# A change to a kernel

A Trainium2 kernel in raw Bass. Each change is traced through the code before it is run; then its result is given, and at the end why.

## The inputs

The reference program's inputs, by name, type and shape:

~~~text
x: float32 [16, 128, 128]
cond_1024: float32 [16, 128]
fside_BxSx3_0: float32 [16, 128, 3]
L0_cond_norm1_w: float32 [128]
L0_cond_qkv_w: float32 [384, 128]
L0_cond_q_norm_w: float32 [8]
L0_cond_k_norm_w: float32 [8]
L0_cond_proj_w: float32 [128, 128]
L0_cond_proj_b: float32 [128]
L0_cond_norm2_w: float32 [128]
L0_cond_w1: float32 [341, 128]
L0_cond_w3: float32 [341, 128]
L0_cond_w2: float32 [128, 341]
L0_cond_ada_w: float32 [768, 128]
L0_cond_ada_b: float32 [768]
L1_cond_norm_g: float32 [128]
L1_cond_norm_b: float32 [128]
L1_cond_Wq: float32 [128, 128]
L1_cond_bq: float32 [128]
L1_cond_Wk: float32 [128, 128]
L1_cond_bk: float32 [128]
L1_cond_Wv: float32 [128, 128]
L1_cond_bv: float32 [128]
L1_cond_emb_W: float32 [128, 256]
L1_cond_emb_b: float32 [256]
L1_cond_sn_g: float32 [128]
L1_cond_sn_b: float32 [128]
L1_cond_out_W: float32 [128, 128]
L1_cond_out_b: float32 [128]
~~~

## The kernel

This version passes the check below. Parts that the changes do not touch are left out, as marked.

~~~python
import math
import numpy as np
import concourse.bass as bass
from concourse import mybir
from concourse.alu_op_type import AluOpType as ALU
from contextlib import ExitStack
F32 = mybir.dt.float32
BF16 = mybir.dt.bfloat16
I32 = mybir.dt.int32
ACT = mybir.ActivationFunctionType
X_AXIS = mybir.AxisListType.X
B, T, D = 16, 128, 128
H = 16
DH = D // H
ROPE = DH // 6 * 6
AXES = ROPE // 2
FFN = int(2 * (4 * D) / 3)
FC = -(-FFN // 128)
LAST = FFN - (FC - 1) * 128
# ... lines 20 to 25 left out
NC = 4
VSTEP = 32
VSIDE = 272
VCOLS = 544
# ... lines 30 to 36 stand in the diff
TWO_PI_C = 2 * math.pi - TWO_PI_A - TWO_PI_B
PI_BELOW = 3.1415925
A1, S1, A2, S2, A3, S3, NMOD = range(7)
# ... lines 40 to 46 stand in the diff
C_UNITS = U + UNIT - 1
CD_STEPS = C_UNITS + 9
JOIN, DRAIN, JOINED = 2, U - 2, U - 2
def is_seq(b):
    return not isinstance(b, int) or 0 <= b < B
def wait(eng, sem, value):
    if not isinstance(value, int) or value > 0:
        eng.wait_ge(sem, value)
# ... lines 55 to 62 left out
def c_rows(u):
    first = UNIT * u if u < U - 1 else UNIT * (U - 1) + u - (U - 1)
    return slice(first, first + c_size(u))
def dit_then_linear_attention(nc, x, cond, pos, norm1_w, qkv_w, q_norm_w, k_norm_w, proj_w, proj_b,
# ... lines 67 to 69 left out
    with ctx:
        def sb(name, shape, dt=F32):
            return ctx.enter_context(nc.sbuf_tensor(name, shape, dt))
        def sem(name):
            return ctx.enter_context(nc.semaphore(name))
# ... lines 75 to 86 left out
        qkw = sb("qkw", [128, 2, DH])
# ... lines 88 to 90 left out
        w1_n = sb("w1_n", [128, FC, D])
        w3_n = sb("w3_n", [128, FC, D])
        w2_n = sb("w2_n", [128, FC * 128])
# ... lines 94 to 100 left out
        w1T = sb("w1T", [128, FC * 128])
        w3T = sb("w3T", [128, FC * 128])
        w2T = sb("w2T", [128, FC, D])
# ... lines 104 to 114 left out
        minus_half = sb("minus_half", [128, MID_B])
# ... lines 116 to 132 left out
        def many(name, count, *shape):
            return [sb(f"{name}{p}", [128, *shape]) for p in range(count)]
        xs = many("xs", NXS, D)
        hT = many("hT", 2, T)
# ... lines 137 to 148 stand in the diff
        qkpad = many("qkpad", NKB, 2, H, PADDED)
        kBD = many("kBD", NKB, 2, 2, T)
        qTs = many("qTs", 2, 2, T)
        qTm = many("qTm", 2, 2, T)
        probs = many("probs", NC, 2, 2, T)
        vpad = many("vpad", NVP, VCOLS)
        oT4 = sb("oT4", [128, 2 * T])
        warm = sb("warm", [128, 512], BF16)
        rsum = sb("rsum", [128, H])
        o = sb("o", [128, H, DH])
# ... lines 159 to 170 left out
        th = [sb(f"th{c}", [128, UNIT * T]) for c in range(FC)]
        yg = [sb(f"yg{c}", [128, UNIT * T]) for c in range(FC)]
        ff = [[sb(f"ff{p}_{c}", [128, UNIT * T]) for c in range(FC)] for p in range(2)]
# ... lines 174 to 187 left out
        qmax = two("qmax", UNIT, H)
        qs = two("qs", UNIT, H, DH)
        qe = two("qe", UNIT, H, DH)
        qsum = sb("qsum", [128, UNIT, H])
        qrec = two("qrec", UNIT, H)
# ... lines 193 to 207 left out
        bank = [ctx.enter_context(nc.psum_tensor(f"bank{i}", [128, 512], F32)) for i in range(8)]
        S_BANK, E_BANK, T_BANK, P_BANK, O_BANK, W_BANK = (0, 1), (2, 3), 4, 5, 6, 7
# ... lines 210 to 224 left out
        consts = sem("consts")
# ... lines 226 to 232 left out
        h_newton = sem("h_newton")
# ... lines 234 to 242 left out
        s_xsT = sem("s_xsT")
        s_hT = sem("s_hT")
        s_qkv = sem("s_qkv")
        s_sq = sem("s_sq")
# ... lines 247 to 252 stand in the diff
        s_r1 = sem("s_r1")
        s_ad = sem("s_ad")
        s_nm = sem("s_nm")
        s_tq = sem("s_tq")
# ... lines 257 to 329 left out
        d_xsT = sem("d_xsT")
        d_hT = sem("d_hT")
        d_th = sem("d_th")
        d_hs = sem("d_hs")
# ... lines 334 to 346 stand in the diff
        def heads(tile):
            return tile.rearrange("p (s h) d -> p s h d", s=2)
        def table(b, kind):
            return rope[:, b, 2 * DH * kind:2 * DH * (kind + 1)].rearrange("p (s d) -> p s d", s=2)
        def rope_part(eng, q, s, sm):
            own, other = s * DH, 2 * DH + s * DH
            for k in range(2):
                w_own = qkw[:, s:s + 1, k:ROPE:2].to_broadcast([128, B, AXES])
                w_other = qkw[:, s:s + 1, 1 - k:ROPE:2].to_broadcast([128, B, AXES])
# ... lines 356 to 373 left out
        def pair(u):
            return slice(u * UNIT, (u + 1) * UNIT)
        def dyn_pair(u):
            return bass.ds(u * UNIT, UNIT)
        def flat(t_):
            return t_[:, :, :].rearrange("p u t -> p (u t)")
# ... lines 380 to 383 left out
        def blocks_gpsimd(g, start=None):
            q = nc.gpsimd
            def wide(t_, u):
                return t_[:, pair(u)].unsqueeze(2).to_broadcast([128, UNIT, D])
# ... lines 388 to 400 left out
            def rms1(u):
                cols = pair(u)
                g.wait_ge(s_sq1, UNIT * u + UNIT)
                q.tensor_scalar(ms1[:, cols], ms1[:, cols], 1.0, EPS0, ALU.mult, ALU.add).then_inc(b_ms, 1)
# ... lines 405 to 444 left out
            for t in c_range():
# ... lines 446 to 448 left out
                if is_part(u):
# ... lines 450 to 452 left out
                    q.tensor_tensor(qs[u % 2][:, 0:n, :, :], qvb[u % 2][:, 0:n, 0:D].rearrange("p u (h d) -> p u h d", d=DH),
                                    qmax[u % 2][:, 0:n, :].unsqueeze(3).to_broadcast([128, n, H, DH]), ALU.subtract).then_inc(c_qs, 1)
# ... lines 455 to 469 left out
        def blocks_scalar(a, start=None):
            q = nc.scalar
            def modulated(dst, u, p, src, shift, scale):
                for j in range(UNIT):
                    last = q.activation(dst[p][:, j, :], src[:, j * T:(j + 1) * T], ACT.Identity,
                                        bias=column(u, j, shift), scale=column(u, j, scale))
                return last
            def tanh(u, c):
                if is_unit(u):
                    a.wait_ge(b_gu, FC * u + c + 1)
                    wait(a, b_y, FC * (u - 1) + c + 1)
                    q.activation(th[c][:, :], gu_bank(u, c)[:, 0:UNIT * T], ACT.Tanh, scale=0.5).then_inc(b_th, 1)
            def b_first(t):
                tanh(t + 2, 0)
            def b_input(u):
                if is_unit(u):
# ... lines 486 to 488 left out
                    wait(a, b_gu, FC * (u - 1))
# ... lines 490 to 507 left out
            for t in c_range():
                u = t - 2
                if is_part(u):
                    a.wait_ge(c_nb, u + 1)
                    wait(a, c_kxTp, u - 1)
                    for j in range(c_size(u)):
                        last = q.activation(kx[u % 2][:, j, :], bank[K_BANK][:, j * T:(j + 1) * T], ACT.Exp,
                                            bias=knb[u % 2][:, j:j + 1])
# ... lines 516 to 533 left out
                if is_part(u):
# ... lines 535 to 537 left out
                    q.activation(qe[u % 2][:, 0:c_size(u), :, :].rearrange("p u h d -> p (u h d)"),
                                 qs[u % 2][:, 0:c_size(u), :, :].rearrange("p u h d -> p (u h d)"), ACT.Exp).then_inc(c_qe, 1)
                u = t - 5
                if is_part(u):
# ... lines 542 to 544 left out
                    for j in range(c_size(u)):
                        b = rows.start + j
                        last = q.activation(hT4[u % 2][:, j, :], bank[XD_BANK][:, j * T:(j + 1) * T], ACT.Identity,
                                            bias=mods[:, b, S3:S3 + 1], scale=mods[:, b, A3:A3 + 1])
                    last.then_inc(d_hT, 1)
                    a.wait_ge(d_hT, u + 1)
                    q.activation(th4[u % 2][:, 0:c_size(u) * T], flat(hT4[u % 2])[:, 0:c_size(u) * T], ACT.Tanh, scale=0.5).then_inc(d_th, 1)
# ... lines 552 to 557 left out
                if is_part(u) and u < DRAIN:
                    a.wait_ge(d_nmr, u + 1)
                    wait(a, d_xsT, u - 1)
                    for j in range(c_size(u)):
                        b = c_rows(u).start + j
                        last = q.activation(xs4[u % 2][:, j, :], y[:, b, :], ACT.Identity,
                                            bias=nmr3[:, b:b + 1], scale=rstd3[:, b:b + 1])
                    last.then_inc(d_xs, 1)
        def blocks_vector(v, start=None):
            q = nc.vector
            def gate_(u, c):
                if is_unit(u):
                    v.wait_ge(b_th, FC * u + c + 1)
                    q.scalar_tensor_tensor(yg[c][:, :], th[c][:, :], 1.0, gu_bank(u, c)[:, 0:UNIT * T], ALU.add,
                                           ALU.mult).then_inc(b_y, 1)
            def gated_(u, c):
                if is_unit(u):
                    v.wait_ge(b_y, FC * u + c + 1)
# ... lines 576 to 617 left out
            def c_step(t):
# ... lines 619 to 708 left out
                if is_part(u):
# ... lines 710 to 712 left out
                    q.tensor_tensor(y[:, c_rows(u), :].rearrange("p u (h d) -> p (u h) d", d=DH),
                                    bank[Y_BANK][:, 0:n * D].rearrange("p (g d) -> p g d", d=DH),
                                    qrec[u % 2][:, 0:n, :].rearrange("p u h -> p (u h)").unsqueeze(2).to_broadcast([128, n * H, DH]),
# ... lines 716 to 723 left out
        def blocks_tensor(e, start=None):
            q = nc.tensor
            def hold_clock(t, count):
                if t > C_UNITS:
                    e.wait_ge(warmed, 1)
                    for _ in range(count):
# ... lines 730 to 734 left out
            def hidden(u, c):
                if is_unit(u):
# ... lines 737 to 740 left out
                    elif u == 1:
                        if c == 1:
                            e.wait_ge(pv_v, V_DONE)
                        else:
                            e.wait_ge(b_ff, FC if c == 0 else FC + 1)
                    elif u == 2:
                        if c == 0:
                            e.wait_ge(b_ff, FC + 2)
                        else:
                            e.wait_ge(s_p, NC * B)
                    else:
                        e.wait_ge(b_ff, FC * (u - 1) + c + 1)
                    q.matmul(gu_bank(u, c)[:, 0:UNIT * T], w1T[:, c * 128:c * 128 + 128], flat(hT2[u % 2]), start=True, stop=True)
                    q.matmul(gu_bank(u, c)[:, UNIT * T:], w3T[:, c * 128:c * 128 + 128], flat(hT2[u % 2]), start=True,
                             stop=True).then_inc(b_gu, 1)
            def back(u, c):
                if is_unit(u):
                    e.wait_ge(b_ff, FC * u + c + 1)
# ... lines 759 to 762 left out
                    for j in range(UNIT):
                        last = q.matmul(bank[F_BANK[j]][:, 0:D], ff[u % 2][c][:, j * T:(j + 1) * T], w2T[:, c, :],
                                        start=c == 0, stop=c == FC - 1)
                    if c == FC - 1:
# ... lines 767 to 770 left out
            def b_input(u):
                if is_unit(u):
# ... lines 773 to 775 left out
                    elif u < 3:
                        e.wait_ge(b_ff, FC)
                    elif u == 3:
                        e.wait_ge(b_ff, 2 * FC)
# ... lines 780 to 820 left out
            def c_step(t):
                u = t - 3
                if is_part(u):
                    hold_clock(t, 2)
                    e.wait_ge(c_kxT, u + 1)
                    if u == 0:
                        e.wait_ge(b_ff, FC * U)
# ... lines 828 to 846 left out
                if is_part(u):
                    hold_clock(t, 2 if t < C_UNITS + 3 else 4)
                    e.wait_ge(d_hs, u + 1)
                    if u == 0:
                        e.wait_ge(pv_a, A_STYLE)
# ... lines 852 to 879 left out
                if is_part(u):
                    hold_clock(t, 4)
                    e.wait_ge(c_kx, u + 1)
                    if u == 0:
                        e.wait_ge(b_ff, FC * U)
# ... lines 885 to 895 left out
        def _(sp):
# ... lines 897 to 902 left out
            sp.dma_start(xin[:, MID_B:, :], x[MID_B:, :, :].rearrange("b t f -> t b f")).then_inc(ld_x, 16)
# ... lines 904 to 909 left out
            for w, wn in ((w1, w1_n), (w3, w3_n)):
                sp.dma_start(wn[:, 0:FC - 1, :], w[0:(FC - 1) * 128, :].rearrange("(c p) f -> p c f", p=128)).then_inc(ld_w, 16)
                sp.dma_start(wn[0:LAST, FC - 1, :], w[(FC - 1) * 128:FFN, :]).then_inc(ld_w, 16)
# ... lines 913 to 924 left out
            sp.wait_ge(pv_a, A_ROWS)
# ... lines 926 to 929 left out
            sp.wait_ge(pv_a, A_SQUARES)
# ... lines 931 to 936 left out
        def _(g):
            q = nc.gpsimd
            q.memset(ident[:, :], 0.0).then_inc(consts, 1)
            g.wait_ge(consts, 1)
            q.affine_select(out=ident[:, :], in_=ident[:, :], compare_op=ALU.not_equal, fill=1.0, base=0,
                            pattern=[[-1, 128]], channel_multiplier=1).then_inc(consts, 1)
            q.memset(ones[:, :], 1.0).then_inc(consts, 1)
            q.memset(minus_half[:, :], -0.5).then_inc(consts, 1)
            q.memset(w1_n[:, FC - 1, :], 0.0).then_inc(padded, 1)
            q.memset(w3_n[:, FC - 1, :], 0.0).then_inc(padded, 1)
            q.memset(w2_n[:, FFN:], 0.0).then_inc(padded, 1)
            q.memset(windows[:, :, :], 1.0)
            q.memset(blocks[:, :], 1.0)
            q.memset(share[:, :], 1.0 / 32)
# ... lines 951 to 968 stand in the diff
                for k in range(first, first + NVP // 2):
                    q.memset(vpad[k][:, :], 0.0).then_inc(seeded_g, 1)
                    g.wait_ge(seeded_g, 2 * k + 1)
# ... lines 972 to 974 left out
            def input_rstd(rows, ready):
                g.wait_ge(pv_v, ready)
                q.tensor_tensor(rstd_x[:, rows], ms[:, rows], minus_half[:, 0:rows.stop - rows.start], ALU.pow).then_inc(p_rstd, 1)
            input_rstd(slice(0, HEAD_B), V_MS)
            g.wait_ge(pv_v, V_QKW)
            for s in range(2):
                own, other = s * DH, 2 * DH + s * DH
                q.tensor_copy(rope[:, :, own + ROPE:own + DH],
                              qkw[:, s:s + 1, ROPE:DH].to_broadcast([128, B, DH - ROPE])).then_inc(pv_g, 1)
                q.memset(rope[:, :, other + ROPE:other + DH], 0.0).then_inc(pv_g, 1)
            values_seeded(NVP // 2)
            g.wait_ge(pv_a, A_SIN)
            rope_part(g, q, 1, pv_g)
            def input_normed(b):
                if not is_seq(b):
                    return
                if b == MID_B:
                    g.wait_ge(pv_a, A_SQUARES)
                    q.tensor_scalar(ms[:, MID_B:], ms[:, MID_B:], 1.0, EPS0, ALU.mult, ALU.add).then_inc(p_ms, 1)
                    g.wait_ge(p_ms, 1)
                    q.tensor_tensor(rstd_x[:, MID_B:], ms[:, MID_B:], minus_half[:, 0:B - MID_B], ALU.pow).then_inc(p_rstd, 1)
                    g.wait_ge(p_rstd, 3)
                    g.wait_ge(s_xs, MID_B)
# ... lines 998 to 1000 left out
            def turned_partner(b):
                if not is_seq(b):
                    return
                g.wait_ge(s_qk, b + 1)
                for k in range(2):
                    last = q.tensor_tensor(heads(partner[b % 2][:, :, :])[:, :, :, k::2], heads(qk[b % NQK][:, :, :])[:, :, :, 1 - k:ROPE:2],
                                           table(b, 1)[:, :, k:ROPE:2].unsqueeze(2).to_broadcast([128, 2, H, AXES]), ALU.mult)
                last.then_inc(s_pa, 1)
            def turned_own(b):
                if not is_seq(b):
# ... lines 1011 to 1014 left out
                q.tensor_tensor(heads(rot[b % 2][:, :, :]), heads(qk[b % NQK][:, :, :]),
                                table(b, 0).unsqueeze(2).to_broadcast([128, 2, H, DH]), ALU.mult).then_inc(s_r1, 1)
            def rsqrt_of_heads(b):
# ... lines 1018 to 1044 stand in the diff
                    return
                g.wait_ge(s_r1, b + 1)
                q.tensor_tensor(rot[b % 2][:, :, 0:ROPE], rot[b % 2][:, :, 0:ROPE], partner[b % 2][:, :, :],
                                ALU.add).then_inc(s_ad, 1)
            def normed(b):
                if not is_seq(b):
                    return
                if b == 1:
                    g.wait_ge(h_newton, EARLY_NEWT)
                else:
                    g.wait_ge(s_newton, NEWT * (b // 2))
# ... lines 1056 to 1059 left out
                q.tensor_tensor(qkpad[b % NKB][:, :, :, :].rearrange("p s h d -> p (s h) d")[:, :, 0:DH], rot[b % 2][:, :, :],
                                ny[b // 2 % 2][:, b % 2, :].unsqueeze(2).to_broadcast([128, 2 * H, DH]),
                                ALU.mult).then_inc(s_nm, 1)
            g.wait_ge(pv_g, N_ROPE)
            g.wait_ge(rope_v, N_ROPE_V)
# ... lines 1065 to 1075 stand in the diff
            rsqrt_of_heads(3)
            normed(2)
            turned_partner(3)
            turned_own(3)
# ... lines 1080 to 1083 left out
            def input_biased(b):
                if not is_seq(b):
                    return
                g.wait_ge(ld_gb1, 16)
                g.wait_ge(pv_a, A_SQUARES)
# ... lines 1089 to 1119 left out
        def _(a):
# ... lines 1121 to 1124 left out
            input_rows(slice(0, HEAD_B), ld_head)
            a.dma_start(posn[:, :].rearrange("p (b c) -> p b c", c=AXES), pos.rearrange("b t c -> t b c")).then_inc(ld_pos, 16)
            input_rows(slice(HEAD_B, MID_B), ld_mid)
            a.preload_act_table(ACT.Sin)
            a.wait_ge(ld_head, 16)
            q.activation(big[:, 0:HEAD_B, :], xin[:, 0:HEAD_B, :], ACT.Square).then_inc(pv_a, 1)
            a.wait_ge(pt, P_QKV)
            q.activation(qkvT[:, :], bank[3][:, 0:3 * D], ACT.Copy).then_inc(pv_a, 1)
            def first_modulations():
                a.wait_ge(pt, P_ADA)
                q.activation(adaT[:, 2 * D:6 * D], bank[2][:, :], ACT.Copy).then_inc(pv_a, 1)
# ... lines 1136 to 1142 left out
            def silu_input():
                a.wait_ge(pv_v, V_COND)
                q.activation(ctanh[:, :], condT[:, :], ACT.Tanh, scale=0.5).then_inc(pv_a, 1)
            def weights(made, src, dst, scale):
                a.wait_ge(pt, made)
                q.activation(dst, src, ACT.Copy, scale=scale).then_inc(pv_a, 1)
            def mod(b, col):
                return mods[:, b, col:col + 1]
            def exp(t, r, i):
                if not is_seq(t):
# ... lines 1153 to 1155 left out
                q.activation(probs[2 * r + i][:, :, :, :].rearrange("p f a t -> p (f a t)"), exp_bank(t, r, i)[:, :],
                             ACT.Exp, scale=SCALE).then_inc(s_p, 1)
            def spread_of(b):
                if not is_seq(b):
# ... lines 1160 to 1162 left out
                q.activation(squared[:, :], x1[:, b, :], ACT.Square, scale=D ** -0.5, accum_out=ms1[:, b:b + 1]).then_inc(s_sq1, 1)
            def modulated_input(b):
                if not is_seq(b):
                    return
                a.wait_ge(s_xsT, b + 1)
                wait(a, s_qkv, b - 1)
                q.activation(hT[b % 2][:, :], front_bank(b)[:, 0:T], ACT.Identity, bias=mod(b, S1), scale=mod(b, A1)).then_inc(s_hT, 1)
            def queries_and_max(b):
                if not is_seq(b):
                    return
                a.wait_ge(s_tp, b + 1)
# ... lines 1174 to 1179 stand in the diff
                a.wait_ge(s_qkv, b + 1)
                wait(a, s_ss, b - 1)
                q.activation(sq[b % 2][:, :, :].rearrange("p h d -> p (h d)"), front_bank(b)[:, 128:128 + 2 * D], ACT.Square).then_inc(s_sq, 1)
            def queries_keys(b):
                if not is_seq(b):
                    return
                wait(a, s_pa, b - NQK + 1)
                wait(a, s_r1, b - NQK + 1)
                q.activation(qk[b % NQK][:, :, :].rearrange("p h d -> p (h d)"), front_bank(b)[:, 128:128 + 2 * D], ACT.Copy).then_inc(s_qk, 1)
            def values(b):
                if not is_seq(b):
                    return
                wait(a, s_o, ROUNDS * (b - NVP + 1))
                if b < NVP:
                    a.wait_ge(seeded_g, 2 * b + 2)
                spread = vpad[b % NVP][:, :].rearrange("p (a c) -> p a c", a=2)[:, :, 0:8 * VSTEP].rearrange(
                    "p a (i c) -> p i a c", c=VSTEP)[:, :, :, 0:DH]
                q.activation(spread, front_bank(b)[:, 384:512].rearrange("p (i a d) -> p i a d", i=8, a=2), ACT.Copy).then_inc(s_v, 1)
            def attended(b):
                if not is_seq(b):
# ... lines 1200 to 1202 left out
                q.activation(oT[:, :], bank[P_BANK][:, 256:384], ACT.Copy).then_inc(s_oT, 1)
            def summed(b):
                if not is_seq(b):
# ... lines 1206 to 1209 left out
            def front(b):
                modulated_input(b)
                squares(b)
                queries_keys(b)
                values(b)
            def square_sums_of_rows():
                a.wait_ge(ld_x, 16)
                for b in range(MID_B, B):
                    q.activation(big[:, b, :], xin[:, b, :], ACT.Square, scale=D ** -0.5, accum_out=ms[:, b:b + 1]).then_inc(pv_a, 1)
            def input_normed(b):
# ... lines 1220 to 1222 left out
                q.activation(xs[b % NXS][:, :], xin[:, b, :], ACT.Identity, scale=rstd_x[:, b:b + 1]).then_inc(s_xs, 1)
            def keys_and_queries(b):
                a.wait_ge(s_tq, b + 1)
                a.wait_ge(masked, 2)
                for k in range(2):
                    q.activation(kBD[b % NKB][:, :, k, :], bank[T_BANK][:, 2 * T:4 * T].rearrange("p (f t) -> p f t", f=2),
                                 ACT.Identity, scale=pmask[:, k:k + 1])
                q.activation(qTs[b % 2][:, :, :].rearrange("p f t -> p (f t)"), bank[T_BANK][:, 0:2 * T], ACT.Identity,
                             scale=rowmask[:, 0:1]).then_inc(s_kq, 1)
            a.wait_ge(pv_v, V_MOD)
            modulated_input(0)
# ... lines 1234 to 1268 stand in the diff
            input_normed(6)
            input_normed(7)
            weights(P_W2, bank[P_BANK][:, 0:FC * 128], w2T[:, :, :].rearrange("p c f -> p (c f)"), 0.5)
            weights(P_W2, bank[P_BANK][:, FC * 128:FC * 128 + 128], projT[:, :], 1.0)
# ... lines 1273 to 1275 left out
            b_first, b_input, b_rest, tanh = blocks_scalar(a)
            for t in range(LAST_A):
                exp(t, 0, 1)
                exp(t, 0, 0)
# ... lines 1280 to 1286 stand in the diff
                if t == B - 3:
                    b_input(1)
                exp(t, 1, 0)
                exp(t, 1, 1)
# ... lines 1291 to 1301 left out
                squares(t + 6)
                queries_keys(t + 6)
                if t >= B:
                    b_rest(t - B)
# ... lines 1306 to 1311 stand in the diff
                    q.activation(nbb[:, :], ident[:, :], ACT.Identity, bias=par[:, R_NB:R_NB + 1], scale=0.0).then_inc(pv_a, 1)
                    q.activation(lin[:, :, :].rearrange("p c f -> p (c f)"), lin_n[:, :, :].rearrange("p c f -> p (c f)"), ACT.Identity,
                                 scale=par[:, R_NG:R_NG + 1]).then_inc(pv_a, 1)
            blocks_scalar(a, 2)
        @block.vector
        def _(v):
            q = nc.vector
            n = 0
            def count(ins):
                nonlocal n
                n += 1
                ins.then_inc(pv_v, 1)
            def did(ins):
                count(ins)
# ... lines 1326 to 1335 left out
            count(q.tensor_copy(par[:, 0:FIRST_ROWS], bank[0][:, 0:FIRST_ROWS]))
            count(q.tensor_copy(condT[:, :], bank[0][:, 32:32 + B]))
            assert n == V_COND
            v.wait_ge(pt, P_ADA1)
            count(q.tensor_copy(adaT[:, 0:2 * D], bank[1][:, 0:2 * D]))
            assert n == V_ADA1
            def mean_squares(rows, ready, done):
                v.wait_ge(pv_a, ready)
                did(q.tensor_reduce(ms[:, rows], big[:, rows, :], X_AXIS, ALU.add))
                did(q.tensor_scalar(ms[:, rows], ms[:, rows], 1.0 / D, EPS0, ALU.mult, ALU.add))
                assert n == done
# ... lines 1347 to 1349 left out
            mean_squares(slice(0, HEAD_B), A_SQUARE, V_MS)
            v.wait_ge(pt, P_MOD)
            did(q.tensor_tensor(modr[:, 0:2, :], bank[4][:, 0:2 * B].rearrange("p (c b) -> p c b", b=B),
                                par[:, R_ADA:R_ADA + 2].unsqueeze(2).to_broadcast([128, 2, B]), ALU.add))
# ... lines 1354 to 1360 stand in the diff
            did(q.tensor_scalar(turns[:, :], posn[:, :], 1.0 / (2 * math.pi), ROUND, ALU.mult, ALU.add))
            did(q.tensor_scalar(turns[:, :], turns[:, :], -ROUND, None, ALU.add))
            v.wait_ge(p_rstd, 1)
            input_normed(0)
# ... lines 1365 to 1369 left out
            count(q.tensor_scalar(r0, r0, PI_BELOW, -PI_BELOW, ALU.min, ALU.max))
# ... lines 1371 to 1375 left out
            def other_modulations():
                v.wait_ge(pt, P_PAR)
                count(q.tensor_copy(par[:, FIRST_ROWS:], bank[1][:, 64:64 + NROW - FIRST_ROWS]))
# ... lines 1379 to 1381 left out
            def gates():
                count(q.tensor_scalar(mods[:, :, A2], modr[:, 4, :], 1.0, par[:, R_N2:R_N2 + 1], ALU.add, ALU.mult))
                count(q.tensor_copy(mods[:, :, S2], modr[:, 3, :]))
                assert n == V_MODS
            def style():
                v.wait_ge(pv_a, A_TANH)
                count(q.scalar_tensor_tensor(csilu[:, :], ctanh[:, :], 1.0, condT[:, :], ALU.add, ALU.mult))
                assert n == V_CSILU
            def biases():
                v.wait_ge(pt, P_BIAS)
                count(q.tensor_copy(bias_qvo[:, :], bank[T_BANK][:, 0:3 * D]))
                count(q.tensor_tensor(bias_k[:, :], bank[T_BANK][:, 3 * D + 2 * B:3 * D + 2 * B + 1], par[:, R_BK:R_BK + 1], ALU.add))
                did(q.scalar_tensor_tensor(embr[:, :, :], bank[T_BANK][:, 3 * D:3 * D + 2 * B].rearrange("p (c b) -> p c b", b=B), 0.5,
                                           par[:, R_EB:R_EB + 2].unsqueeze(2).to_broadcast([128, 2, B]), ALU.mult, ALU.add))
                count(q.tensor_scalar(mods[:, :, A3], embr[:, 0, :], 1.0, par[:, R_SG:R_SG + 1], ALU.add, ALU.mult))
# ... lines 1397 to 1399 left out
            def centred():
                v.wait_ge(pt, P_LIN)
                count(q.tensor_copy(linc[:, :, :].rearrange("p c f -> p (c f)"), bank[T_BANK][:, 0:3 * D]))
                assert n == V_DONE
            def masks():
                v.wait_ge(consts, N_CONSTS)
# ... lines 1406 to 1408 left out
            def rowmax(b, r, i):
                if not is_seq(b):
# ... lines 1411 to 1418 left out
            def reciprocals(b):
                if not is_seq(b):
# ... lines 1421 to 1423 left out
            def attended(b):
                if not is_seq(b):
# ... lines 1426 to 1428 left out
                q.tensor_tensor(o[:, :, :], sums(b)[:, :, 0:DH], rsum[:, :].unsqueeze(2).to_broadcast([128, H, DH]),
                                ALU.mult).then_inc(s_on, 1)
            def keys_apart(b):
                if not is_seq(b):
# ... lines 1433 to 1439 left out
            def queries(b):
                if not is_seq(b):
# ... lines 1442 to 1444 left out
            def gated_projection(b):
                if not is_seq(b):
# ... lines 1447 to 1453 left out
            def after_attention(b):
                if not is_seq(b):
                    return
                v.wait_ge(s_x1g, b + 1)
                v.wait_ge(s_xb, b + 1)
                q.tensor_tensor(x1[:, b, :], x1g[:, :], xin[:, b, :], ALU.add).then_inc(s_x1, 1)
            def square_sums(b):
# ... lines 1461 to 1496 stand in the diff
                q.tensor_tensor(qkpad[b % NKB][:, :, :, :].rearrange("p s h d -> p (s h) d")[:, :, 0:DH], rot[b % 2][:, :, :],
# ... lines 1498 to 1516 stand in the diff
            rowmax(0, 1, 1)
            rowmax(1, 0, 0)
            rowmax(1, 0, 1)
            square_sums(4)
            rowmax(1, 1, 0)
            rowmax(1, 1, 1)
# ... lines 1523 to 1529 stand in the diff
                rowmax(t + 2, 0, 1)
                reciprocals(t - 1)
                gated_projection(t - 2)
                attended(t - 1)
                keys_apart(t + 3)
                queries(t + 3)
                rowmax(t + 2, 1, 0)
# ... lines 1537 to 1543 stand in the diff
                if t == B - 3:
                    biases()
                if t == B - 2:
                    centred()
# ... lines 1548 to 1553 left out
                    gated_(1, 2)
                if t >= B:
                    b_first(t - B)
                    b_fed(t - B)
# ... lines 1558 to 1563 stand in the diff
        def _(e):
            q = nc.tensor
            e.wait_ge(consts, 2)
            e.wait_ge(ld_first, N_FIRST)
# ... lines 1568 to 1573 left out
            e.wait_ge(consts, 3)
# ... lines 1575 to 1584 left out
            def first_modulations():
                e.wait_ge(ld_ada, 16)
                for c in range(2, 6):
                    last = q.transpose(bank[2][:, (c - 2) * 128:(c - 1) * 128], ada_n[:, c, :], ident[:, :])
                last.then_inc(pt, 1)
            def prepare_modulations():
                e.wait_ge(pv_a, A_ADA)
# ... lines 1592 to 1598 left out
            def prepare_hidden(src):
                e.wait_ge(ld_w, N_W)
                for c in range(FC):
                    last = q.transpose(bank[P_BANK][:, c * 128:c * 128 + 128], src[:, c, :], ident[:, :])
                last.then_inc(pt, 1)
            def prepare_outputs():
                for c in range(FC):
                    q.transpose(bank[P_BANK][:, c * 128:c * 128 + 128], w2_n[:, c * 128:c * 128 + 128], ident[:, :])
                e.wait_ge(ld_proj, 32)
                q.transpose(bank[P_BANK][:, FC * 128:FC * 128 + 128], proj_n[:, :], ident[:, :]).then_inc(pt, 1)
            def modulation_rows():
                e.wait_ge(pv_a, A_GB)
# ... lines 1611 to 1614 left out
            def prepare_biases():
                e.wait_ge(pv_a, A_STYLE)
# ... lines 1617 to 1619 left out
                e.wait_ge(consts, 5)
# ... lines 1621 to 1632 left out
            def early_scores(b, rs):
                for f in range(2):
                    for r in rs:
                        for i in range(2):
                            row = 32 * (2 * (1 - r) + i)
                            rows = slice(row, row + 32)
# ... lines 1639 to 1642 left out
            def round_(t, r):
                b = t + 2
                if is_seq(b):
# ... lines 1646 to 1648 left out
                if is_seq(t):
# ... lines 1650 to 1652 left out
                for f in range(2):
                    if is_seq(b):
                        for i in range(2):
                            row = 32 * (2 * (1 - r) + i)
                            rows = slice(row, row + 32)
# ... lines 1658 to 1661 left out
                    if is_seq(t):
                        for k in range(2):
                            for i in range(2):
                                row = 32 * (2 * r + i)
                                rows = slice(row, row + 32)
# ... lines 1667 to 1670 left out
            def exponents(t):
# ... lines 1672 to 1674 left out
                for f in range(2):
                    for k in range(2):
                        for r in range(2):
                            for i in range(2):
                                row = 32 * (2 * r + i)
                                rows = slice(row, row + 32)
# ... lines 1681 to 1684 left out
            def projection(b):
                if not is_seq(b):
# ... lines 1687 to 1691 left out
            def token_major(b):
                if not is_seq(b):
# ... lines 1694 to 1703 left out
            def queries_and_keys(b):
                if not is_seq(b):
                    return
                if b == 0:
                    e.wait_ge(h_nm, 1)
                else:
                    e.wait_ge(s_nm, b)
                wait(e, s_kq, b)
                halves(bank[T_BANK], 2 * T, b, 1)
                halves(bank[T_BANK], 0, b, 0).then_inc(s_tq, 1)
            def input_turned(b):
                if not is_seq(b):
                    return
                e.wait_ge(s_xs, b + 1)
                wait(e, s_v, b - 1 if b < FRONT_B else b)
                q.transpose(front_bank(b)[:, 0:T], xs[b % NXS][:, :], ident[:, :]).then_inc(s_xsT, 1)
            def queries_keys_values(b):
                if not is_seq(b):
                    return
                e.wait_ge(s_hT, b + 1)
                q.matmul(front_bank(b)[:, 128:512], hT[b % 2][:, :], qkvT[:, :], start=True, stop=True).then_inc(s_qkv, 1)
            def queries_and_max(b):
                if not is_seq(b):
# ... lines 1727 to 1729 left out
                halves(bank[P_BANK], 0, b, 0).then_inc(s_tp, 1)
            def weighted_values(b, r):
                if not is_seq(b):
                    return
                e.wait_ge(s_p, NC * b + 2 * r + 2)
                if r == 0:
# ... lines 1736 to 1738 left out
                    if b == 0:
                        e.wait_ge(pv_a, A_ROWS)
# ... lines 1741 to 1748 left out
            def attended(b):
                if not is_seq(b):
# ... lines 1751 to 1753 left out
                q.transpose(bank[P_BANK][:, 256:384], o[:, :, :].rearrange("p h d -> p (h d)"), ident[:, :]).then_inc(s_oTp, 1)
            input_turned(0)
            input_turned(1)
# ... lines 1757 to 1785 stand in the diff
            e.wait_ge(s_qTm, 1)
            prepare_outputs()
            modulation_rows()
            b_first, b_input, b_rest, hidden = blocks_tensor(e)
            for t in range(LAST_A):
# ... lines 1791 to 1798 left out
                if t == 0:
                    e.wait_ge(pv_a, A_DONE)
                queries_and_max(t + 1)
                queries_and_keys(t + 3)
                input_turned(t + 6)
# ... lines 1804 to 1816 left out
                queries_keys_values(t + 6)
# ... lines 1818 to 1849 left out
~~~

## The check

Each version is built for the chip and then run in the instruction-level simulator with its race detector on. The run must end, and the outputs must be finite and agree with the reference within bounds. A version can fail by a data race, a semaphore race, a deadlock, NaN or inf, wrong values, a read of memory that it has not written, or a refusal by the build. The simulator fills memory that was never written with NaN and refuses most reads of bytes that still belong to an earlier tile.

## Change 1, to the kernel above

~~~diff
--- before.py
+++ after.py
@@ -30,7 +30,7 @@
 NKB, NVP, NXS, NQK = 4, 8, 4, 4
 EPS0, EPS1 = 1e-6, 1e-5
 SCALE = DH ** -0.5
-MAGIC = 0x5F3759DF
+SPLIT = 2.0 ** 66
 ROUND = 1.5 * 2.0 ** 23
 TWO_PI_A = 6.28125
 TWO_PI_B = float(np.float32(round((2 * math.pi - TWO_PI_A) * 2 ** 21) / 2 ** 21))
@@ -40,7 +40,7 @@
 R_ADA, R_N1, R_PB, R_N2, R_NG, R_NB, R_BK, R_EB, R_SG, R_SB, NROW = 0, 6, 7, 8, 9, 10, 11, 12, 14, 15, 16
 FIRST_ROWS = 7
 HEAD_B, MID_B, EARLY = 4, 8, 2
-FIFTH6, FIVE4, THREE2 = -5.0 / 3.0, 1.25, 1.5
+THREE2 = 1.5
 FRONT_B = 6
 TBL = 4 * DH
 LAST_A, LAST_POOL = B + 2, B + 1
@@ -137,12 +137,15 @@
         qk = many("qk", NQK, 2 * H, DH)
         sq = many("sq", 2, 2 * H, DH)
         nms = many("nms", 2, 2, 2 * H)
+        nr = many("nr", 2, 2, 2, 2 * H)
+        nl = sb("nl", [128, 2, 2, 2 * H])
+        ne = many("ne", 2, 2, 2, 2 * H)
         ns = many("ns", 2, 2, 2 * H)
         ny = many("ny", 2, 2, 2 * H)
         nt = sb("nt", [128, 2, 2 * H])
-        nw = sb("nw", [128, 2, 2 * H])
         nt_early = sb("nt_early", [128, 2, 2 * H])
-        nw_early = sb("nw_early", [128, 2, 2 * H])
+        eps = sb("eps", [128, 1])
+        half_eps = sb("half_eps", [128, 1])
         three_halves = sb("three_halves", [128, 2, 2 * H])
         partner = many("partner", 2, 2 * H, ROPE)
         rot = many("rot", 2, 2 * H, DH)
@@ -247,6 +250,8 @@
         s_qk = sem("s_qk")
         s_v = sem("s_v")
         s_ss = sem("s_ss")
+        s_nr = sem("s_nr")
+        s_ln = sem("s_ln")
         s_sd = sem("s_sd")
         s_newton = sem("s_newton")
         s_pa = sem("s_pa")
@@ -334,13 +339,13 @@
         d_op = sem("d_op")
         d_gated = sem("d_gated")
         ld_gate = sem("ld_gate")
-        NEWT, SEED, EARLY_NEWT = 10, 3, 7
+        NEWT, EARLY_NEWT = 5, 4
         N_FIRST, N_SMALL, N_W, N_REST = 16 * 3, 16 * 8, 16 * 5, 16 * 8
-        N_CONSTS = 10
+        N_CONSTS = 12
         N_ROPE, N_ROPE_V = 8, 4
         P_COND, P_ADA1, P_MOD, P_QKV, P_ADA, P_MODS, P_PAR, P_W1, P_W3, P_W2, P_ROWS, P_BIAS, P_LIN = range(1, 14)
-        A_SQUARE, A_QKV, A_MID, A_SIN, A_ADA, A_W1, A_W3, A_TANH, A_GB, A_DONE, A_ROWS, A_SQUARES, A_STYLE = (
-            1, 2, 3, 4, 5, 6, 7, 8, 9, 11, 12, 20, 23)
+        A_SQUARE, A_QKV, A_MID, A_SIN, A_ADA, A_W1, A_W3, A_GB, A_DONE, A_ROWS, A_SQUARES, A_TANH, A_STYLE = (
+            1, 2, 3, 4, 5, 6, 7, 8, 10, 11, 19, 20, 23)
         V_COND, V_ADA1, V_MS, V_MOD, V_QKW, V_ANG, V_MSMID, V_MODR, V_MODS, V_CSILU, V_BIAS, V_DONE = (
             2, 3, 5, 8, 9, 18, 20, 22, 24, 25, 31, 32)
         block = ctx.enter_context(nc.Block())
@@ -951,18 +956,20 @@
             for p in range(2):
                 q.memset(qvb[p][:, :, 2 * D:], 1.0)
             q.memset(three_halves[:, :, :], 1.5).then_inc(consts, 1)
-            g.wait_ge(consts, 5)
+            q.memset(eps[:, :], EPS0).then_inc(consts, 1)
+            q.memset(half_eps[:, :], 0.5 * EPS0).then_inc(consts, 1)
+            g.wait_ge(consts, 7)
             q.tensor_scalar(centre[:, :], ident[:, :], 1.0, -1.0 / D, ALU.mult, ALU.add)
             q.affine_select(out=windows[:, :, :], in_=windows[:, :, :], compare_op=ALU.is_ge, fill=0.0, base=0,
                             pattern=[[0, 2], [-PADDED, 8]], channel_multiplier=1).then_inc(consts, 1)
             bl = blocks[:, :].rearrange("p (a b) -> p a b", b=DH)
             q.affine_select(out=bl, in_=bl, compare_op=ALU.is_ge, fill=0.0, base=0,
                             pattern=[[-DH, H], [0, DH]], channel_multiplier=1).then_inc(consts, 1)
-            g.wait_ge(consts, 6)
+            g.wait_ge(consts, 8)
             for k, width in ((0, PADDED), (1, DH)):
                 q.affine_select(out=windows[:, k, :], in_=windows[:, k, :], compare_op=ALU.is_ge, fill=0.0, base=width - 1,
                                 pattern=[[PADDED, 8]], channel_multiplier=-1).then_inc(consts, 1)
-            g.wait_ge(consts, 7)
+            g.wait_ge(consts, 9)
             q.affine_select(out=bl, in_=bl, compare_op=ALU.is_ge, fill=0.0, base=DH - 1,
                             pattern=[[DH, H], [0, DH]], channel_multiplier=-1).then_inc(consts, 1)
             def values_seeded(first):
@@ -1018,27 +1025,17 @@
                 if not is_seq(b) or b % 2 == 0:
                     return
                 j = b // 2
-                y_, s_, t_, w_ = ny[j % 2][:, :, :], ns[j % 2][:, :, :], nt[:, :, :], nw[:, :, :]
+                y_, s_, t_, e_ = ny[j % 2][:, :, :], ns[j % 2][:, :, :], nt[:, :, :], ne[j % 2]
                 done = NEWT * (j - 1)
-                g.wait_ge(s_sd, SEED * (j + 1))
+                g.wait_ge(s_sd, j + 1)
+                q.tensor_tensor(y_, e_[:, 0, :, :], e_[:, 1, :, :], ALU.mult).then_inc(s_newton, 1)
+                g.wait_ge(s_newton, done + 1)
                 q.tensor_tensor(t_, y_, y_, ALU.mult).then_inc(s_newton, 1)
-                g.wait_ge(s_newton, done + 1)
+                g.wait_ge(s_newton, done + 2)
                 q.tensor_tensor(t_, t_, s_, ALU.mult).then_inc(s_newton, 1)
-                g.wait_ge(s_newton, done + 2)
+                g.wait_ge(s_newton, done + 3)
                 q.tensor_tensor(t_, three_halves[:, :, :], t_, ALU.subtract).then_inc(s_newton, 1)
-                g.wait_ge(s_newton, done + 3)
-                q.tensor_tensor(y_, y_, t_, ALU.mult).then_inc(s_newton, 1)
                 g.wait_ge(s_newton, done + 4)
-                q.tensor_tensor(t_, y_, y_, ALU.mult).then_inc(s_newton, 1)
-                g.wait_ge(s_newton, done + 5)
-                q.tensor_tensor(w_, t_, s_, ALU.mult).then_inc(s_newton, 1)
-                g.wait_ge(s_newton, done + 6)
-                q.tensor_scalar(t_, w_, 1.0, FIFTH6, ALU.mult, ALU.add).then_inc(s_newton, 1)
-                g.wait_ge(s_newton, done + 7)
-                q.tensor_tensor(t_, t_, w_, ALU.mult).then_inc(s_newton, 1)
-                g.wait_ge(s_newton, done + 8)
-                q.tensor_scalar(t_, t_, 1.0, FIVE4, ALU.mult, ALU.add).then_inc(s_newton, 1)
-                g.wait_ge(s_newton, done + 9)
                 q.tensor_tensor(y_, y_, t_, ALU.mult).then_inc(s_newton, 1)
             def added(b):
                 if not is_seq(b):
@@ -1065,11 +1062,11 @@
             turned_partner(0)
             turned_own(0)
             added(0)
-            input_rstd(slice(HEAD_B, MID_B), V_MSMID)
             turned_partner(1)
             turned_own(1)
             added(1)
             normed(1)
+            input_rstd(slice(HEAD_B, MID_B), V_MSMID)
             turned_partner(2)
             turned_own(2)
             added(2)
@@ -1174,6 +1171,24 @@
                 wait(a, s_e0, ROUNDS * (b - 1))
                 wait(a, s_e1, ROUNDS * (b - 1))
                 q.activation(qTm[b % 2][:, :, :].rearrange("p f t -> p (f t)"), bank[P_BANK][:, 0:2 * T], ACT.Copy).then_inc(s_qTm, 1)
+            def logs_of_heads(b):
+                if not is_seq(b) or b % 2 == 0:
+                    return
+                j = b // 2
+                a.wait_ge(s_nr, j + 1)
+                if j == 0:
+                    a.wait_ge(consts, N_CONSTS)
+                if j == 2:
+                    a.wait_ge(h_newton, EARLY_NEWT)
+                wait(a, s_newton, NEWT * (j - 2))
+                q.activation(ns[j % 2][:, :, :], nms[j % 2][:, :, :], ACT.Identity, bias=half_eps[:, 0:1], scale=0.5 / DH)
+                q.activation(nl[:, :, :, :], nr[j % 2][:, :, :, :], ACT.Ln, bias=eps[:, 0:1], scale=1.0 / DH).then_inc(s_ln, 1)
+            def roots_of_heads(b):
+                if not is_seq(b) or b % 2 == 0:
+                    return
+                j = b // 2
+                a.wait_ge(s_ln, j + 1)
+                q.activation(ne[j % 2][:, :, :, :], nl[:, :, :, :], ACT.Exp, scale=-0.5).then_inc(s_sd, 1)
             def squares(b):
                 if not is_seq(b):
                     return
@@ -1234,35 +1249,39 @@
             modulated_input(1)
             input_squares(slice(HEAD_B, MID_B), ld_mid)
             angles()
+            a.preload_act_table_set("natural_log_exp_and_others")
+            queries_keys(0)
             squares(0)
-            queries_keys(0)
+            squares(1)
             values(0)
-            squares(1)
             queries_keys(1)
+            values(1)
             modulated_input(2)
-            values(1)
+            logs_of_heads(1)
+            roots_of_heads(1)
             modulated_input(3)
+            first_modulations()
             squares(2)
             queries_keys(2)
             values(2)
-            first_modulations()
             squares(3)
             queries_keys(3)
             values(3)
+            weights(P_W1, bank[P_BANK][:, 0:FC * 128], w1T[:, :], 1.0)
+            logs_of_heads(3)
+            roots_of_heads(3)
             input_normed(4)
             input_normed(5)
+            keys_and_queries(1)
             modulated_input(4)
-            weights(P_W1, bank[P_BANK][:, 0:FC * 128], w1T[:, :], 1.0)
+            weights(P_W3, bank[P_BANK][:, 0:FC * 128], w3T[:, :], 1.0)
             squares(4)
             queries_keys(4)
             values(4)
             modulated_input(5)
-            keys_and_queries(1)
-            weights(P_W3, bank[P_BANK][:, 0:FC * 128], w3T[:, :], 1.0)
             squares(5)
             queries_keys(5)
             values(5)
-            silu_input()
             a.wait_ge(pv_v, V_MODR)
             q.activation(gbias[:, :], modr[:, 2, :], ACT.Identity, scale=par[:, R_PB:R_PB + 1]).then_inc(pv_a, 1)
             queries_and_max(0)
@@ -1280,7 +1299,9 @@
                 if t >= B:
                     b_first(t - B)
                     b_input(t - B + 3)
+                logs_of_heads(t + 5)
                 queries_and_max(t + 1)
+                roots_of_heads(t + 5)
                 modulated_input(t + 6)
                 if t == B - 6:
                     b_input(0)
@@ -1306,6 +1327,8 @@
                 summed(t)
                 values(t + 6)
                 spread_of(t - 2)
+                if t == B - 5:
+                    silu_input()
                 if t == B - 4:
                     a.wait_ge(ld_rest, N_REST)
                     q.activation(outw[:, :], outw_n[:, :], ACT.Copy, scale=0.5).then_inc(pv_a, 1)
@@ -1354,7 +1377,7 @@
             count(q.tensor_scalar(mods[:, :, A1], modr[:, 1, :], 1.0, par[:, R_N1:R_N1 + 1], ALU.add, ALU.mult))
             count(q.tensor_copy(mods[:, :, S1], modr[:, 0, :]))
             assert n == V_MOD
-            count(q.tensor_scalar(qkw[:, :, :].rearrange("p s d -> p (s d)"), bank[4][:, 64:64 + 2 * DH], THREE2, None, ALU.mult))
+            count(q.tensor_copy(qkw[:, :, :].rearrange("p s d -> p (s d)"), bank[4][:, 64:64 + 2 * DH]))
             assert n == V_QKW
             v.wait_ge(ld_pos, 16)
             r0, r1, r2 = ang[:, 0, :], ang[:, 1, :], ang[:, 2, :]
@@ -1461,36 +1484,25 @@
                 if not is_seq(b):
                     return
                 v.wait_ge(s_sq, b + 1)
+                wait(v, s_sd, b // 2 - 1)
                 q.tensor_reduce(nms[b // 2 % 2][:, b % 2, :], sq[b % 2][:, :, :], X_AXIS, ALU.add).then_inc(s_ss, 1)
-            def seeds(b):
+            def ranges(b):
                 if not is_seq(b) or b % 2 == 0:
                     return
                 j = b // 2
-                m_, s_, y_ = nms[j % 2][:, :, :], ns[j % 2][:, :, :], ny[j % 2][:, :, :]
                 v.wait_ge(s_ss, b + 1)
-                wait(v, s_newton, NEWT * (j - 2))
-                q.tensor_scalar(s_, m_, 0.5 / DH, 0.5 * EPS0, ALU.mult, ALU.add).then_inc(s_sd, 1)
-                v.wait_ge(s_sd, SEED * j + 1)
-                q.tensor_scalar(m_.bitcast(I32), s_.bitcast(I32), 1, None, ALU.logical_shift_right).then_inc(s_sd, 1)
-                v.wait_ge(s_sd, SEED * j + 2)
-                wait(v, s_nm, 2 * (j - 2) + 1 if j > 1 else 0)
-                q.tensor_scalar(y_.bitcast(I32), m_.bitcast(I32), -1.0, float(MAGIC - 2 ** 22), ALU.mult, ALU.add).then_inc(s_sd, 1)
+                q.tensor_scalar(nr[j % 2][:, 0, :, :], nms[j % 2][:, :, :], SPLIT, None, ALU.min)
+                q.tensor_scalar(nr[j % 2][:, 1, :, :], nms[j % 2][:, :, :], DH / SPLIT, float(DH), ALU.mult, ALU.max).then_inc(s_nr, 1)
             def early_rsqrt():
-                y_, s_, t_, w_ = ny[0][:, :, :], ns[0][:, :, :], nt_early[:, :, :], nw_early[:, :, :]
-                v.wait_ge(s_sd, SEED)
+                y_, s_, t_, e_ = ny[0][:, :, :], ns[0][:, :, :], nt_early[:, :, :], ne[0]
+                v.wait_ge(s_sd, 1)
+                q.tensor_tensor(y_, e_[:, 0, :, :], e_[:, 1, :, :], ALU.mult).then_inc(h_newton, 1)
+                v.wait_ge(h_newton, 1)
                 q.tensor_tensor(t_, y_, y_, ALU.mult).then_inc(h_newton, 1)
-                v.wait_ge(h_newton, 1)
+                v.wait_ge(h_newton, 2)
                 q.scalar_tensor_tensor(t_, t_, -1.0, s_, ALU.mult, ALU.mult).then_inc(h_newton, 1)
-                v.wait_ge(h_newton, 2)
+                v.wait_ge(h_newton, 3)
                 q.scalar_tensor_tensor(y_, t_, THREE2, y_, ALU.add, ALU.mult).then_inc(h_newton, 1)
-                v.wait_ge(h_newton, 3)
-                q.tensor_tensor(t_, y_, y_, ALU.mult).then_inc(h_newton, 1)
-                v.wait_ge(h_newton, 4)
-                q.tensor_tensor(w_, t_, s_, ALU.mult).then_inc(h_newton, 1)
-                v.wait_ge(h_newton, 5)
-                q.scalar_tensor_tensor(t_, w_, FIFTH6, w_, ALU.add, ALU.mult).then_inc(h_newton, 1)
-                v.wait_ge(h_newton, 6)
-                q.scalar_tensor_tensor(y_, t_, FIVE4, y_, ALU.add, ALU.mult).then_inc(h_newton, 1)
                 v.wait_ge(h_newton, EARLY_NEWT)
             def early_normed(b):
                 v.wait_ge(s_ad, b + 1)
@@ -1498,19 +1510,19 @@
                                 ny[0][:, b, :].unsqueeze(2).to_broadcast([128, 2 * H, DH]), ALU.mult).then_inc(h_nm, 1)
             v.wait_ge(pv_a, A_SIN)
             rope_part(v, q, 0, rope_v)
+            mean_squares(slice(HEAD_B, MID_B), A_MID, V_MSMID)
             square_sums(0)
-            mean_squares(slice(HEAD_B, MID_B), A_MID, V_MSMID)
             masks()
             square_sums(1)
-            seeds(1)
+            ranges(1)
             early_rsqrt()
             early_normed(0)
             square_sums(2)
-            square_sums(3)
             other_modulations()
             keys_apart(0)
             queries(0)
-            seeds(3)
+            square_sums(3)
+            ranges(3)
             rowmax(0, 0, 0)
             rowmax(0, 0, 1)
             rowmax(0, 1, 0)
@@ -1523,7 +1535,7 @@
             keys_apart(2)
             queries(2)
             square_sums(5)
-            seeds(5)
+            ranges(5)
             b_fed, b_first, b_rest, gate_, gated_ = blocks_vector(v)
             for t in range(LAST_A):
                 rowmax(t + 2, 0, 0)
@@ -1537,7 +1549,7 @@
                 rowmax(t + 2, 1, 1)
                 after_attention(t - 2)
                 square_sums(t + 6)
-                seeds(t + 6)
+                ranges(t + 6)
                 if B - 6 <= t < B - 3:
                     gate_(0, t - (B - 6))
                     gated_(0, t - (B - 6))
@@ -1558,6 +1570,7 @@
                     b_rest(t - B)
                 if t == 0:
                     gates()
+                if t == B - 4:
                     style()
             blocks_vector(v, 2)
         @block.tensor
@@ -1757,29 +1770,29 @@
             e.wait_ge(pv_a, A_QKV)
             queries_keys_values(0)
             queries_keys_values(1)
+            first_modulations()
             input_turned(2)
-            first_modulations()
             input_turned(3)
             queries_keys_values(2)
             queries_keys_values(3)
             prepare_modulations()
+            queries_and_keys(0)
             prepare_hidden(w1_n)
-            input_turned(4)
-            queries_and_keys(0)
-            queries_keys_values(4)
-            input_turned(5)
             e.wait_ge(s_kq, 1)
             e.wait_ge(pv_v, V_MODR)
             early_scores(0, (0, 1))
             queries_and_keys(1)
+            input_turned(4)
+            input_turned(5)
             e.wait_ge(pv_a, A_W1)
             prepare_hidden(w3_n)
-            queries_keys_values(5)
             e.wait_ge(s_kq, 2)
             e.wait_ge(s_max, 2)
             early_scores(1, (0,))
+            queries_keys_values(4)
             e.wait_ge(pv_a, A_W3)
             queries_and_max(0)
+            queries_keys_values(5)
             e.wait_ge(s_max, 4)
             early_scores(1, (1,))
             queries_and_keys(2)
~~~

### Trace

1. The hunks in order.
- Constants: `MAGIC` becomes `SPLIT = 2.0 ** 66`; `FIFTH6` and `FIVE4` go.
- Buffers: `nr`, `nl`, `ne`, `eps`, `half_eps` are added; `nw` and `nw_early` go.
- Semaphores `s_nr` and `s_ln` are added. `NEWT` is 5, `EARLY_NEWT` 4, `N_CONSTS` 12; the `A_*` numbers are re-ordered.
- Pool: two memsets are added and the `consts` waits shift by two; the Newton chain shrinks; `input_rstd` moves after `normed(1)`.
- Scalar: `logs_of_heads` and `roots_of_heads` are new; the prologue is re-ordered with a table preload; `silu_input` moves to t = B-5.
- Vector: `qkw` becomes a plain copy; `seeds` becomes `ranges`; `early_rsqrt` is shorter; `mean_squares` and `square_sums` are re-ordered; `style()` moves to t = B-4.
- Tensor: the prologue is re-ordered.

2. Does the arithmetic still give an inverse root? `nr[.,0]` is min(n, 2^66) and `nr[.,1]` is max(8n/2^66, 8). After `scale=1.0 / DH` and the bias, the two logs are of n/8 + 1e-6 (capped at 2^63) and of about 1 for ordinary n. Exp at -0.5 and the product give rsqrt(n/8 + 1e-6). `ns` is 0.5 times the mean plus half epsilon, and one step y(1.5 - s·y²) follows. The early form (-s·y² + `THREE2`)·y is the same. The removed chain carried a constant factor that `qkw` compensated with `THREE2`; that factor leaves both places. The values agree.

3. Do the `consts` numbers hold? Five old increments, then eps 6, half_eps 7, windows 8, blocks 9, the two window cuts 10 and 11, the last blocks 12. `wait_ge(consts, 8)` covers windows, 9 covers blocks, and `N_CONSTS` is 12. `logs_of_heads(1)` waits for 12 before it reads `eps` and `half_eps`. The Tensor waits on 2, 3 and 5 keep their meaning.

4. Are the rotating buffers guarded? For j = 2 `logs_of_heads(5)` waits `h_newton` 4, so the early reads of `ns[0]` and `ne[0]` are over. For j = 3 it waits `s_newton` 5, which is all of j = 1. `square_sums(b)` waits `s_sd` ≥ b//2 - 1: for j = 2 that is 1, so the Ln and Identity of j = 0 have read `nr[0]` and `nms[0]` before Vector rewrites them.

`ny[0]` at j = 2 is written on Pool after `s_sd` 3. That follows Scalar's `keys_and_queries(1)`, which waits `s_tq` 2; Tensor raises it after `h_nm` 1 and `s_nm` 1, so both old readers have ended. These hold.

5. Newton counts: `h_newton` runs 1, 2, 3, 4 against `EARLY_NEWT` 4. `s_newton` for j = 1 has done = 0 and runs 1 to 5; `normed(2)` waits 5. For j = 7, done is 30 and the last is 35. They agree.

6. `pv_a` counts on Scalar: SIN 4, `first_modulations` 5, W1 6, W3 7, gbias 8, the W2 pair 10, rows 11, eight squares 19, `silu_input` 20 at t = 11, then 21 to 23 at t = 12. They match the new tuple. On Vector, `style()` at t = 12 is count 25, before `biases()` at t = 13. Where Tensor calls `prepare_biases` is left out, so no claim is made about its order against `style()`.

7. The Scalar prologue order. The old order for sequence 0 was `squares(0)`, `queries_keys(0)`, `values(0)`. The new one is
`queries_keys(0)`
`squares(0)`
`squares(1)`
`values(0)`.
What orders the first read of `front_bank(0)[:, 128:128 + 2 * D]` behind the matmul that writes it? The writer is `q.matmul(front_bank(b)[:, 128:512], hT[b % 2][:, :], qkvT[:, :], start=True, stop=True).then_inc(s_qkv, 1)` on Tensor.

The body of `queries_keys` is printed whole: `wait(a, s_pa, b - NQK + 1)`, `wait(a, s_r1, b - NQK + 1)`, then the Copy. For b = 0 both values are 0 - 4 + 1 = -3, and `wait` issues nothing unless the value is positive. The `s_qkv` wait stands only in `squares`: `a.wait_ge(s_qkv, b + 1)`. So `queries_keys(0)` issues with no wait of its own.

8. Does an earlier Scalar wait cover it? `modulated_input(0)` and `modulated_input(1)` wait `s_xsT` 1 and 2; their `wait(a, s_qkv, b - 1)` values are -1 and 0, so nothing is emitted. Tensor's `input_turned(0)` and `input_turned(1)` precede `queries_keys_values(0)`, so `s_xsT` says nothing of the matmul. The matmul itself waits `s_hT` 1, raised by `modulated_input(0)`, and is thus later than that instruction.

`input_squares(slice(HEAD_B, MID_B), ld_mid)` is passed a load semaphore. `angles()` is left out; it makes `A_SIN` from Vector's angles, and the Vector steps printed up to there wait on `P_MOD`, `ld_pos`, `p_rstd` and `A_SQUARE`. `P_MOD` is 3, raised before the qkv work; the `pt` increment after it in Tensor order, `P_ADA`, is not waited for there. Vector's first link to qkv is `square_sums(0)` through `s_sq`, raised by `squares(0)`, which is later on Scalar. No printed line orders the two.

9. Consequence: Scalar's Copy reads 256 columns of a PSUM bank that Tensor's matmul writes, with nothing between. The Trainium skill's architecture overview says engines run in parallel and meet only through semaphores, and its PSUM page says a TensorE write and a ScalarE read on one bank and quadrant collide. Even if the angle work makes the Copy late in practice, the order is luck, and a race detector goes by order.

For b = 1 `squares(1)` stands before `queries_keys(1)`, so `s_qkv` 2 is taken; b = 2 to 5 and the loop keep squares first. Only trip 0 is open.

10. The other places: `values(0)` remains the last reader of `front_bank(0)`, so `input_turned(2)` with `s_v` 1 is sound. The moved `first_modulations()` on Tensor still gives P_QKV 4 then P_ADA 5 and fills `bank[2]`, as before. Whether the named table set is accepted by the preload call cannot be seen; the Trainium skill lists that set as holding exp and ln.

11. Weighing: the arithmetic, the counts and the rotations close. The unwaited read in `queries_keys(0)` is present on every schedule, being a missing edge between Scalar and Tensor on one PSUM bank. A read of unwritten PSUM is possible only if the Copy really arrives first, which the long angle work makes less likely. The forecast is a data race on the front bank of sequence 0.

Verdict before the run: it fails with a data race (chance of passing: 6 in 100).

### Result

The version failed with a data race.

~~~text
PsumBankConflict: PSUM bank conflict (core 0): Activation READ(bank7) and the earlier PE WRITE(bank7) both use PSUM bank 7, partitions 0-31, and nothing orders them: the earlier instruction is PE instruction #13 and engine Activation is only synchronized with PE instructions through #12.
Prior Instruction I-2847 :  PE Matmult wait:S[s_hT]>=1 out=[dt.float32@bank7_set+128:[[512, 128], [1, 384]]] in=[dt.float32@qkvT_set:[[384, 128], [1, 384]], dt.float32@hT0_set:[[128, 128], [1, 128]]] start_tensor_calc=True stop_tensor_calc=True tile_size=(128, 128) tile_position=(0, 0)  update:S[s_qkv]++1
Current Instruction I-769 : ACT Activation out=[dt.float32@qk0_set:[[256, 128], [1, 256]]] in=[dt.float32@bank7_set+128:[[512, 128], [1, 256]], 0, 1, 0] func=ActivationFunctionType.Copy  update:S[s_qk]++1
~~~

## Trying a fix

Step 7 found this fault: PE instruction #13, waiting `s_hT` 1, is the matmul for sequence 0, and the Activation Copy into `qk0` is `queries_keys(0)`, issued without an `s_qkv` wait. A wait there keeps the changed order and covers every call.

~~~diff
--- before.py
+++ after.py
@@ -1199,4 +1199,5 @@
                 if not is_seq(b):
                     return
+                a.wait_ge(s_qkv, b + 1)
                 wait(a, s_pa, b - NQK + 1)
                 wait(a, s_r1, b - NQK + 1)
~~~

The Copy of sequence 0 now waits for the matmul's own increment of `s_qkv`. Both `modulated_input(0)` and `modulated_input(1)` precede it on Scalar, so the first two matmuls can run and no cycle appears. For later sequences `squares` has already taken the same count. No increment is added. The remaining risk is a second fault that this one hid, in the reordered prologue, the left-out bank users or the late `style()`. Chance of passing: 80 in 100.

The patched version passed the check.

The run confirms that one wait on `s_qkv` closes the race and that no second fault shows in the simulator; the patched version was not run on a chip. The patch cures the fault and keeps `queries_keys(0)` ahead of `squares(0)`. From b = 1 on the wait repeats one that `squares(b)` has taken. The same wait just before the call `queries_keys(0)` would also do; swapping the two calls back would give up that part of the change.

## Why change 1 failed

The rule that decides the case is on the Trainium skill's PSUM page: accesses by two engines to one PSUM bank and quadrant need an ordering between them. Before the change `squares(0)` stood ahead on the same queue, and its `a.wait_ge(s_qkv, b + 1)` held the copy back too.

On a chip the copy may overtake the matmul and take old data, or overlap it, which that page says raises `PSUM_COLLISION` with mostly wrong reads. Whether the timing would meet on a chip is not run.

The trace in hindsight. The forecast of the trace was right, and steps 7 and 8 decided it.

Step 8 rested partly on the left-out `angles()`; the message settles that doubt, since Activation's knowledge of PE ends one instruction short of the matmul. Step 10's "is sound" for `input_turned(2)` leans on the left-out `front_bank`. The patched version keeps the changed order, the table preload and the rsqrt arithmetic, so the check accepts them. The trace named no second fault, and the run showed none.

To carry over. When calls on one engine's queue are re-ordered, check for each moved call whether its own body waits for the producer of what it reads, or whether it leaned on a wait inside the call that used to stand before it. Evaluate guarded waits at the first trip, where a zero or negative value emits nothing.
